# A change to a kernel

A Trainium2 kernel in raw Bass. Each change is traced through the code before it is run; then its result is given, and at the end why.

## The inputs

From the reference program:

~~~python
kernel_name = 'mk_seq_preln_d1_jaxref_r8_38cda3'
_drawn_inputs = setup_inputs
def setup_inputs(seed: int=0):
    np.random.seed(seed)
    _w = jnp.asarray
    def _L0_attn_setup():
        import jax, jax.numpy as jnp
        import numpy as np
        HEADS, D_MODEL, D_V = (16, 128, 64)
        D_K = D_MODEL // HEADS
        key = jax.random.key(seed)
        k1, k2, k3, k4, k5 = jax.random.split(key, 5)
        B, T = (2, 256)
        s = 1.0 / np.sqrt(D_MODEL)
        return {'x': jax.random.normal(k1, (B, T, D_MODEL), dtype=jnp.float32), 'Wq': jax.random.normal(k2, (D_MODEL, HEADS * D_K), dtype=jnp.float32) * s, 'Wk': jax.random.normal(k3, (D_MODEL, HEADS * D_K), dtype=jnp.float32) * s, 'Wv': jax.random.normal(k4, (D_MODEL, HEADS * D_V), dtype=jnp.float32) * s, 'Wo': jax.random.normal(k5, (HEADS * D_V, D_MODEL), dtype=jnp.float32) * (1.0 / np.sqrt(HEADS * D_V))}
    _L0_attn_in = _L0_attn_setup()
    def _L0_ffn_setup():
        import jax, jax.numpy as jnp
        import numpy as np
        NUM_EXPERTS = 8
        EXPERT_CAPACITY = 2.0
        key = jax.random.key(seed)
        k1, k2, k3, k4 = jax.random.split(key, 4)
        B, T, C, H, E = (4, 512, 128, 512, NUM_EXPERTS)
        x = jax.random.normal(k1, (B, T, C), jnp.float32)
        gate_w = jax.random.normal(k2, (C, E), jnp.float32) * 0.02
        w1 = jax.random.normal(k3, (E, C, H), jnp.float32) * 0.02
        w2 = jax.random.normal(k4, (E, H, C), jnp.float32) * 0.02
        return {'x': x, 'gate_w': gate_w, 'w1': w1, 'w2': w2}
    _L0_ffn_in = _L0_ffn_setup()
    _d = {'L0_attn_x': _L0_attn_in['x'], 'L0_attn_Wq': _L0_attn_in['Wq'], 'L0_attn_Wk': _L0_attn_in['Wk'], 'L0_attn_Wv': _L0_attn_in['Wv'], 'L0_attn_Wo': _L0_attn_in['Wo'], 'L0_ffn_gate_w': _L0_ffn_in['gate_w'], 'L0_ffn_w1': _L0_ffn_in['w1'], 'L0_ffn_w2': _L0_ffn_in['w2']}
    _x0 = _d['L0_attn_x']
    _d['L0_attn_x'] = jax.random.normal(jax.random.fold_in(jax.random.key(seed), 1), (16, 256, 128), dtype=_x0.dtype)
    del _x0
    return _d
def setup_inputs(seed=0):
    import zlib
    import numpy as np
    out = dict(_drawn_inputs(seed))
    spreads = {}
    factors = {'L0_ffn_gate_w': 5.358, 'L0_ffn_w1': 4.79, 'L0_ffn_w2': 4.711}
    for name, (base, spread) in spreads.items():
        noise = np.random.default_rng([zlib.crc32(name.encode()), seed]).standard_normal(out[name].shape)
        drawn = base * np.exp(spread * noise) if base else spread * noise
        out[name] = jnp.asarray(drawn.astype(out[name].dtype))
    for name, factor in factors.items():
        out[name] = (out[name] * factor).astype(out[name].dtype)
    return out
~~~

## The kernel

This version passes the check below. Parts that the changes do not touch are left out, as marked.

~~~python
import numpy as np
import concourse.bass as bass
from concourse import mybir
from contextlib import ExitStack
F32 = mybir.dt.float32
F32R = mybir.dt.float32r
BF16 = mybir.dt.bfloat16
U32 = mybir.dt.uint32
ALU = mybir.AluOpType
ACT = mybir.ActivationFunctionType
AX = mybir.AxisListType
P = 128
B, T, D = 16, 256, 128
TB = T // P
H, DK, DV = 16, 8, 64
HG = 4
G = H // HG
ROWS = P // HG
HALF = P // 2
UNITS = B * G
E, FF = 8, 512
# ... lines 22 to 25 left out
RING = 2
def has(index, n):
    return not isinstance(index, int) or 0 <= index < n
def await_count(engine, sem, count):
    if not isinstance(count, int) or count > 0:
        engine.wait_ge(sem, count)
def bcast(ap, axis, n):
    ap = ap.unsqueeze(axis)
    shape = list(ap.shape)
    shape[axis] = n
    return ap.broadcast_to(shape)
def f32(ap):
    return ap.bitcast(F32)
def block_kernel(nc, x, w_q, w_k, w_v, w_o, gate_w, w1, w2, out):
    x_tiles = x.rearrange("b (t p) d -> p (b t) d", p=P)
    out_tiles = out.rearrange("b (t p) d -> p (b t) d", p=P)
    with ExitStack() as ctx:
        def sb(name, shape, dt=F32, scope=ctx):
            return scope.enter_context(nc.sbuf_tensor(name, shape, dt))
        def sem(name, scope=ctx):
            return scope.enter_context(nc.semaphore(name))
        x_all = sb("x_all", [P, B * TB, D])
        xg_hi = sb("xg_hi", [P, B * TB, D], F32R)
        xg_lo = sb("xg_lo", [P, B * TB, D], F32R)
        gate_logit = sb("gate_logit", [P, B * TB, E])
        ident = sb("ident", [P, P])
        w1_raw = sb("w1_raw", [P, E, FF])
        with nc.sbuf_tensor("k_diag_even", [P, G, HG, T], F32R) as k_diag_even:
            pass
        w2_sb = sb("w2_sb", [P, E, HC, D])
        experts_loaded = sem("experts_loaded")
        attention(nc, x_tiles, w_q, w_k, w_v, w_o, gate_w, w1, w2,
                  x_all, xg_hi, xg_lo, gate_logit, ident, w1_raw, w2_sb, k_diag_even, experts_loaded)
        experts(nc, out_tiles, x_all, xg_hi, xg_lo, gate_logit, ident, w1_raw, w2_sb,
                experts_loaded)
def attention(nc, x_tiles, w_q, w_k, w_v, w_o, gate_w, w1, w2,
              x_all, xg_hi, xg_lo, gate_logit, ident, w1_raw, w2_sb, k_diag_even, experts_loaded):
    with ExitStack() as ctx:
        def sb(name, shape, dt=F32):
            return ctx.enter_context(nc.sbuf_tensor(name, shape, dt))
# ... lines 66 to 69 left out
        wqk_raw = sb("wqk_raw", [P, 2, H * DK])
        wv_raw = sb("wv_raw", [P, H * DV])
        wqk_hi = sb("wqk_hi", [P, 2, H * DK], F32R)
        wqk_lo = sb("wqk_lo", [P, 2, H * DK], F32R)
        wv_hi = sb("wv_hi", [P, H * DV], F32R)
        wv_lo = sb("wv_lo", [P, H * DV], F32R)
        wo_sb = sb("wo_sb", [P, H * DV // P, D])
        gate_sb = sb("gate_sb", [P, E])
# ... lines 78 to 87 left out
        mv1 = sb("mv1", [P, TB, 2])
        var1 = sb("var1", [P, TB])
        rstd1 = sb("rstd1", [P, TB])
        xn1 = sb("xn1", [P, TB, D])
        bn6b = sb("bn6b", [P, TB, 6])
        mv2 = sb("mv2", [P, TB, 2])
        var2 = sb("var2", [P, TB])
        rstd2 = sb("rstd2", [P, TB])
        xn2 = sb("xn2", [P, TB, D])
        xn2T = sb("xn2T", [P, T])
# ... lines 98 to 104 stand in the diff
        k_diag = [k_diag_even, sb("k_diag_odd", [P, G, HG, T], F32R)]
        q_rows = nc.dram_tensor("q_rows", [H, 4, DK, T], F32).ap()
        k_rows = nc.dram_tensor("k_rows", [H, 4, DK, T], F32).ap()
        neg_max = sb("neg_max", [P, RING, 2, HG])
        sums = sb("sums", [P, RING, 2, HG])
        inv = sb("inv", [P, RING, 2, HG])
        prob = [sb(f"prob{r}", [P, HG * 3 * P]) for r in range(RING)]
        probn = [sb(f"probn{r}", [P, HG * 3 * P]) for r in range(RING)]
        probT = [sb(f"probT{r}", [P, HG * 3 * P]) for r in range(RING)]
        s0_ps = ps("s0_ps", [P, HG, P])
        s1_ps = ps("s1_ps", [P, HG, T])
        t_ps = [ps(f"t_ps{r}", [P, 512]) for r in range(RING)]
        ctx_ps = ps("ctx_ps", [P, 2, T])
        misc_ps = [ps(f"misc_ps{r}", [P, 512]) for r in range(RING)]
# ... lines 119 to 122 left out
        wo_loaded = sem("wo_loaded")
# ... lines 124 to 127 left out
        w_hi = sem("w_hi")
        w_lo = sem("w_lo")
# ... lines 130 to 132 left out
        rstd1_done = sem("rstd1_done")
        xn1_ready = sem("xn1_ready")
        xT_done = sem("xT_done")
        xT_hi_done = sem("xT_hi_done")
        xT_ready = sem("xT_ready")
        qk_done = sem("qk_done")
        qk_hi_done = sem("qk_hi_done")
        qk_lo_done = sem("qk_lo_done")
# ... lines 141 to 143 left out
        v_ready = sem("v_ready")
# ... lines 145 to 147 left out
        max1 = sem("max1")
        exp0 = sem("exp0")
        exp1 = sem("exp1")
        filled0 = sem("filled0")
        inv0 = sem("inv0")
        inv1 = sem("inv1")
        normed = sem("normed")
        t_done = sem("t_done")
        t_act = sem("t_act")
        t_dve = sem("t_dve")
        ctx_done = sem("ctx_done")
        ctx_ready = sem("ctx_ready")
        wo_done = sem("wo_done")
        x1_ready = sem("x1_ready")
        bn2_done = sem("bn2_done")
        stats2 = sem("stats2")
        var2_done = sem("var2_done")
        rstd2_done = sem("rstd2_done")
        xn2_ready = sem("xn2_ready")
        x2T_done = sem("x2T_done")
        x2T_ready = sem("x2T_ready")
        xg_hi_done = sem("xg_hi_done")
        xg_lo_done = sem("xg_lo_done")
        gate_done = sem("gate_done")
        gate_ready = sem("gate_ready")
# ... lines 173 to 176 left out
        def store_rows(engine, source, rows):
            w, to, copies = rows
            for copy in copies:
                engine.dma_start(to[:, copy, :, :], f32(source[:, w, :])).then_inc(qk_stored, 16)
# ... lines 181 to 190 left out
        def _(sp):
            def load_x(i):
                part = slice(XPARTS[i] * TB, XPARTS[i + 1] * TB)
                sp.dma_start(x_all[:, part, :], x_tiles[:, part, :]).then_inc(x_loaded[i], 16)
# ... lines 195 to 197 left out
            sp.dma_start(wv_raw[:, :], w_v).then_inc(wv_loaded, 16)
            load_x(1)
            sp.dma_start(wo_sb[:, :, :], w_o.rearrange("(c p) n -> p c n", p=P)).then_inc(wo_loaded, 16)
            sp.dma_start(gate_sb[:, :], gate_w).then_inc(wo_loaded, 16)
            for b in range(B):
                sp.wait_ge(qk_hi_done, b + 1)
                await_count(sp, qk_loaded, QK_LOADS * b)
                store_rows(sp, qk_hi, Q_HI)
                if b > 0:
                    store_rows(sp, qk_hi, K_HI)
                sp.wait_ge(qk_lo_done, b + 1)
                store_rows(sp, qk_lo, Q_LO)
                if b > 0:
                    store_rows(sp, qk_lo, K_LO)
# ... lines 212 to 214 left out
                await_count(sp, s1_done, G * (b - 1))
                sp.dma_start(f32(qT[b % RING][:, :, :]),
                             q_rows.rearrange("(j i) r d t -> (i r d) j t", j=G)).then_inc(qk_loaded, 16)
                for i in range(HG):
                    sp.dma_start(f32(k_diag[b % RING][i * ROWS:(i + 1) * ROWS, :, i, :]),
                                 k_rows.rearrange("(j i) r d t -> i (r d) j t", j=G)[i]).then_inc(qk_loaded, 16)
# ... lines 221 to 225 left out
            sp.wait_ge(s1_done, G * (B - 1))
            sp.dma_start(w2_sb[:, :, :, :], w2.rearrange("e (k p) c -> p e k c", p=P)).then_inc(experts_loaded, 16)
        @block.gpsimd
        def _(pool):
            nc.gpsimd.memset(ident[:, :], 0.0).then_inc(consts, 1)
# ... lines 231 to 235 left out
            for m in (ident, ident_bf):
# ... lines 237 to 264 left out
                                            fill=MASKED, base=-at, pattern=[[0, HALF]], channel_multiplier=1).then_inc(halves, 1)
                    nc.gpsimd.affine_select(out=half_rows[:, 1, lower], in_=half_rows[:, 1, lower], compare_op=ALU.not_equal,
                                            fill=1.0, base=-at, pattern=[[0, HALF]], channel_multiplier=1).then_inc(halves, 1)
                    nc.gpsimd.affine_select(out=half_rows[:, 1, upper], in_=half_rows[:, 1, upper], compare_op=ALU.not_equal,
                                            fill=0.0, base=-at, pattern=[[0, HALF]], channel_multiplier=1).then_inc(halves, 1)
                    pool.wait_ge(halves, 7 if at < HALF else 10)
                nc.gpsimd.memset(f32(k_diag[1][:, :, :, :]), 0.0).then_inc(zeroed, 1)
# ... lines 272 to 284 stand in the diff
                        pool.wait_ge(var1_done, b + 3)
                        nc.gpsimd.tensor_tensor(rstd1[:, :], var1[:, :], neg_half[:, :], ALU.pow).then_inc(rstd1_done, 1)
                        if isinstance(b, int) and b == -2:
                            zeros_and_masks()
                    if j == 0 and has(b - 2, B):
                        pool.wait_ge(stats2, b - 1)
# ... lines 291 to 296 stand in the diff
                            probn[r][:, HG * P:].rearrange("p (i k) -> p i k", i=HG),
                            prob[r][:, HG * P:].rearrange("p (i k) -> p i k", i=HG),
                            bcast(inv[:, r, 1, :], 2, T), ALU.mult).then_inc(normed, 1)
            batches(pool, batch)
        @block.scalar
        def _(act):
            act.wait_ge(wqk_loaded, 32)
            for w in range(2):
                nc.scalar.activation(wqk_hi[:, w, :], wqk_raw[:, w, :], ACT.Copy,
                                     scale=(DK ** -0.5 if w == 0 else 1.0)).then_inc(w_hi, 1)
            def exps(r, block_, scores, keys, first, done):
                for i in range(HG):
                    last = nc.scalar.activation(
                        prob[r][:, first + i * keys:first + (i + 1) * keys], scores[:, i, :], ACT.Exp,
                        bias=neg_max[:, r, block_, i:i + 1], accum_out=sums[:, r, block_, i:i + 1])
                last.then_inc(done, 1)
            def batch(b, par):
# ... lines 314 to 337 stand in the diff
                            store_rows(act, qk_hi, K_HI)
                            act.wait_ge(wv_loaded, 16)
# ... lines 340 to 345 stand in the diff
                        act.wait_ge(v_done, w + 1)
# ... lines 347 to 356 stand in the diff
            batches(act, batch)
        @block.vector
        def _(dve):
            def norm_stats(src, bn, mv, bn_done, bn_count, stats_done):
                nc.vector.memset(holds_wait[:, :], 0.0)
                for tb in range(TB):
                    last = nc.vector.bn_stats(bn[:, tb, :], src(tb))
                last.then_inc(bn_done, 1)
                dve.wait_ge(bn_done, bn_count)
                nc.vector.memset(holds_wait[:, :], 0.0)
                for tb in range(TB):
                    last = nc.vector.bn_aggr(mv[:, tb, :], bn[:, tb, :])
                last.then_inc(stats_done, 1)
            def norm(dst, src, mv, rstd, done):
                for tb in range(TB):
                    last = nc.vector.tensor_scalar(dst[:, tb, :], src(tb), mv[:, tb, 0:1], rstd[:, tb:tb + 1],
                                                   ALU.subtract, ALU.mult)
                last.then_inc(done, 1)
            def split_qk_weights():
                dve.wait_ge(w_hi, 2)
                nc.vector.scalar_tensor_tensor(out=wqk_lo[:, 0, :], in0=wqk_raw[:, 0, :], scalar=DK ** -0.5,
                                               in1=f32(wqk_hi[:, 0, :]), op0=ALU.mult, op1=ALU.subtract).then_inc(w_lo, 1)
                nc.vector.tensor_tensor(wqk_lo[:, 1, :], wqk_raw[:, 1, :], f32(wqk_hi[:, 1, :]),
                                        ALU.subtract).then_inc(w_lo, 1)
            def batch(b, par):
                for j in range(G):
                    u = b * G + j
                    r1, r2, rm = (j + 1) % RING, j % RING, (j + 1) % RING
                    if has(u + 1, UNITS):
# ... lines 386 to 406 stand in the diff
                        dve.wait_ge(exp0, u + 2)
                        nc.vector.reciprocal(inv[:, r1, 0, :], sums[:, r1, 0, :]).then_inc(inv0, 1)
                    if has(u + 2, UNITS) and has(u + 1, UNITS):
                        nc.vector.tensor_copy(s0_ps[:, :, :], bcast(causal[:, :], 1, HG)).then_inc(filled0, 1)
                    if j == 0 and has(b + 2, B):
                        if isinstance(b, int) and b < 0:
                            dve.wait_ge(x_loaded[b + 2], 16)
                        if isinstance(b, int) and b == 2:
# ... lines 415 to 446 stand in the diff
                        nc.vector.tensor_copy(probT[rm][:, 1024:1536], t_ps[rm][:, :]).then_inc(t_dve, 1)
                    if has(u + 2, UNITS):
# ... lines 449 to 461 stand in the diff
            batches(dve, batch)
        @block.tensor
        def _(pe):
            pe.wait_ge(consts2, 3)
            def split_product(out_, w_h, w_l, x_h, x_l):
# ... lines 467 to 478 stand in the diff
                    r1, r2, rm = (j + 1) % RING, j % RING, (j + 1) % RING
                    if has(u + 1, UNITS):
                        q, kb = (j + 1) % G, par if j < 3 else 1 - par
                        if isinstance(u, int) and u == -1:
                            pe.wait_ge(halves, 10)
                        await_count(pe, exp1, u + 1)
                        tiles = ((slice(0, HALF), 0), (slice(HALF, P), 2))
                        for rows, i in tiles:
                            nc.tensor.matmul(s1_ps[:, i:i + 2, :], qT[kb][rows, q, P:T], k_diag[kb][rows, q, i:i + 2, :],
                                             start=True, stop=False, skip_group_check=True)
                        for half in range(2):
                            cols = slice(P + half * HALF, P + (half + 1) * HALF)
                            for rows, i in tiles:
                                last = nc.tensor.matmul(s1_ps[:, i:i + 2, cols], half_rows[rows, half, :],
# ... lines 493 to 500 stand in the diff
                        q0 = probn[rm][:, 0:HG * P].rearrange("p (i k) -> p i k", i=HG)
                        q1 = probn[rm][:, HG * P:].rearrange("p (i k) -> p i k", i=HG)
                        for f in range(2):
                            await_count(pe, *((t_act, w * 2) if f == 0 else (t_dve, w)))
                            t = t_ps[rm if f == 0 else 1 - rm][:, :].rearrange("p (i q) -> p i q", i=2)
                            for i in range(2):
# ... lines 507 to 512 stand in the diff
                        pe.wait_ge(t_act, w * 2 + 2)
                        pe.wait_ge(t_dve, w + 1)
                        pe.wait_ge(v_ready, w - g + 2 * (g // 2) + 2)
                        await_count(pe, ctx_ready, w)
                        pt = probT[r2]
                        for pair in range(2):
                            for kb in range(TB):
                                for half in range(2):
                                    i = 2 * pair + half
                                    h = g * HG + i
                                    rhs = (pt[:, i * T:(i + 1) * T] if kb == 0 else
                                           pt[:, HG * T + i * P:HG * T + (i + 1) * P])
                                    last = nc.tensor.matmul(ctx_ps[half * DV:(half + 1) * DV, pair, kb * P:T],
# ... lines 526 to 541 stand in the diff
                        if isinstance(u, int) and u == -2:
                            pe.wait_ge(w_hi, 3)
                            pe.wait_ge(w_lo, 3)
# ... lines 545 to 561 stand in the diff
                            pe.wait_ge(qk_loaded, QK_LOADS * (b + 2))
                        await_count(pe, filled0, u + 2)
                        if isinstance(u, int) and u == -2:
# ... lines 565 to 597 stand in the diff
        def sb(name, shape, dt=F32):
            return ctx.enter_context(nc.sbuf_tensor(name, shape, dt))
        def ps(name, shape):
            return ctx.enter_context(nc.psum_tensor(name, shape, F32))
        def sem(name):
            return ctx.enter_context(nc.semaphore(name))
        TILES = B * TB
        EP = E // 2
# ... lines 606 to 609 left out
        LAST = B - QB
        w1_hi = sb("w1_hi", [P, E, FF], F32R)
        w1_lo = sb("w1_lo", [P, E, FF], F32R)
        neg_top = sb("neg_top", [P, TILES])
        shifted = sb("shifted", [P, TILES, E])
        total = sb("total", [P, TILES])
        inv_total = sb("inv_total", [P, TILES])
        probs = sb("probs", [P, TB, B, E])
        left = sb("left", [P, T])
# ... lines 619 to 626 left out
        col_no = sb("col_no", [P, T], BF16)
        toks = [sb(f"toks{r}", [P, LB, E * CAP], BF16) for r in range(RING)]
        pick = [sb(f"pick{r}", [P, TB, E * CAP], F32R) for r in range(RING)]
        xin_hi = [sb(f"xin_hi{r}", [P, E, QB, CAP], F32R) for r in range(RING)]
        xin_lo = [sb(f"xin_lo{r}", [P, E, QB, CAP], F32R) for r in range(RING)]
        hT = [w1_raw[:, r * EP:(r + 1) * EP, :].rearrange("p (h a) (k n) -> p h (a k) n", h=2, n=QB * CAP)
              for r in range(RING)]
        y_sb = [sb(f"y_sb{r}", [P, QB, D]) for r in range(RING)]
        y_parts = [sb(f"y_parts{r}", [P, QB, EP, 2, D], F32R) for r in range(RING)]
        place = [sb(f"place{r}", [P, EP, T], F32R) for r in range(RING)]
        tok_rows = nc.dram_tensor("tok_rows", [P, CAP], BF16).ap()
        pick_hi_ps = [ps(f"pick_hi_ps{r}", [P, E, CAP]) for r in range(RING)]
        pick_lo_ps = [ps(f"pick_lo_ps{r}", [P, E, CAP]) for r in range(RING)]
        h_ps = [ps(f"h_ps{r}", [P, 2, QB * CAP]) for r in range(RING)]
        y_ps = ps("y_ps", [P, QB, D])
        out_ps = ps("out_ps", [P, TB, 2, D])
        last_place = [part[:, :, :].rearrange("p t (a n) -> p (t a) n", a=2) for part in pick]
        last_out_ps = [to[:, :, :].rearrange("p (t a e) s -> p t a (e s)", t=TB, a=2)
                       for to in (*pick_hi_ps, *pick_lo_ps)]
# ... lines 646 to 680 left out
        def _(sp):
# ... lines 682 to 685 left out
            for i in range(LOADS):
                await_count(sp, pick_ready, (i - 1) * LB)
                sp.dma_start(toks[i % RING][:, :, :],
                             bcast(rows[i * LB:(i + 1) * LB, :], 0, P)).then_inc(toks_loaded[i], 16)
            with sp.Fori(0, B) as b:
                sp.wait_ge(out_ready, b + 1)
                sp.dma_start(out_tiles[:, bass.ds(b * TB, TB), :], x_all[:, bass.ds(b * TB, TB), :]).then_inc(stored, 16)
            sp.wait_ge(stored, 16 * B)
        @block.gpsimd
        def _(pool):
# ... lines 696 to 700 left out
            for ep in range(EP):
                pair = slice(2 * ep, 2 * ep + 2)
                pool.wait_ge(w1_hi_done, ep + 1)
                nc.gpsimd.tensor_tensor(w1_lo[:, pair, :], w1_raw[:, pair, :], f32(w1_hi[:, pair, :]),
                                        ALU.subtract).then_inc(w1_ready, 1)
            for m in range(B):
                parts = y_parts[m // QB % RING]
                pool.wait_ge(y_hi_ready, m + 1)
                nc.gpsimd.tensor_tensor(parts[:, :, m % EP, 1, :], y_sb[m % RING][:, :, :],
                                        f32(parts[:, :, m % EP, 0, :]), ALU.subtract).then_inc(y_lo_ready, 1)
        @block.scalar
        def _(act):
# ... lines 713 to 715 left out
            for ep in range(EP):
                pair = slice(2 * ep, 2 * ep + 2)
                nc.scalar.activation(w1_hi[:, pair, :], w1_raw[:, pair, :], ACT.Copy).then_inc(w1_hi_done, 1)
            def split_y(m):
                act.wait_ge(y_ready, m + 1)
                await_count(act, out_done, (m // QB - 1) * QB)
                nc.scalar.activation(y_parts[m // QB % RING][:, :, m % EP, 0, :], y_sb[m % RING][:, :, :],
                                     ACT.Copy).then_inc(y_hi_ready, 1)
            for n in STEPS:
                b = n + 4
                if has(b, B):
                    act.wait_ge(pick_done, b + 1)
                    await_count(act, h_done, (b // QB - 1) * 16)
                    nc.scalar.activation(xin_hi[b // QB % RING][:, :, b % QB, :], pick_hi_ps[b % RING][:, :, :],
                                         ACT.Copy).then_inc(xin_hi_ready, 1)
                m = n - 2
                if has(n, B):
                    if n < RING:
                        act.wait_ge(w1_ready, EP // RING * (n + 1))
                    await_count(act, y_done, n - 1)
# ... lines 736 to 744 left out
        def _(dve):
# ... lines 746 to 774 left out
            nc.vector.tensor_copy(tok_twice[:, :, :], bcast(at, 1, 2)).then_inc(twice_ready, 1)
            nc.vector.tensor_copy(prob_twice[:, :, :],
                                  bcast(top8[:, :, :].rearrange("p k s -> p (k s)"), 1, 2)).then_inc(twice_ready, 1)
            dve.wait_ge(twiceT_done, 1)
            for to, source in ((slot_tok, h_ps[1][:, 0, 0:P]), (slot_prob, h_ps[1][:, 0, P:2 * P])):
                by_pair = source.rearrange("p (b ep h) -> p h ep b", b=B, h=2)
                for half in range(2):
                    rows = slice(half * CAP, (half + 1) * CAP)
                    nc.vector.tensor_copy(to[rows, :, :], by_pair[rows, half, :, :]).then_inc(slots_ready, 1)
            dve.wait_ge(numbered, 2)
            def picks(b):
                if has(b, B):
                    if b % LB == 0:
                        dve.wait_ge(toks_loaded[b // LB], 16)
                    await_count(dve, pick_done, b - 1)
# ... lines 790 to 807 left out
            for n in STEPS:
                picks(n + 5)
                b = n + 4
                if has(b, B):
                    dve.wait_ge(pick_done, b + 1)
                    await_count(dve, h_done, (b // QB - 1) * 16)
# ... lines 814 to 818 left out
                if has(b, B - RING):
                    await_count(dve, out_done, b - 1)
# ... lines 821 to 826 left out
                if has(m, B):
# ... lines 828 to 830 left out
                    await_count(dve, y_lo_ready, m - 1)
                    chances = slot_prob[:, m % EP, m // QB * QB:(m // QB + 1) * QB]
                    nc.vector.tensor_tensor(y_sb[m % RING][:, :, :], y_ps[:, :, :], bcast(chances, 2, D),
                                            ALU.mult).then_inc(y_ready, 1)
# ... lines 835 to 837 left out
        def _(pe):
            def out_product(b, pairs):
                for tb in range(TB):
                    for ep in pairs:
                        last = nc.tensor.matmul(out_ps_of(b)[:, tb, :, :], place_of(b)[:, ep, tb * P:(tb + 1) * P],
                                                y_parts[b // QB % RING][:, b % QB, ep, :, :],
                                                start=(ep == 0 and (b < LAST or tb == 0)), stop=(ep == EP - 1),
                                                skip_group_check=b >= LAST)
# ... lines 846 to 852 left out
            nc.tensor.transpose(h_ps[1][:, 0, P:2 * P], prob_twice[:, :, :].rearrange("p h s -> p (h s)"),
                                ident[:, :]).then_inc(twiceT_done, 1)
            for n in STEPS:
                b = n + 4
                if has(b, B):
                    pe.wait_ge(pick_ready, b + 1)
                    await_count(pe, xin_hi_ready, b - 1)
                    await_count(pe, xin_lo_ready, b - 1)
# ... lines 861 to 865 left out
                if has(n, B):
# ... lines 867 to 873 left out
                    for k in range(4):
                        e = 2 * (n % EP) + k // 2
                        await_count(pe, h_ready, 4 * n + k - 1)
                        for c in range(2):
# ... lines 878 to 880 left out
                            to = h_ps[k % 2][:, c, :]
# ... lines 882 to 886 left out
                if has(b, LAST):
                    pe.wait_ge(place_ready, b + 1)
                    pe.wait_ge(y_lo_ready, (b // QB + 1) * EP)
                    await_count(pe, out_ready, b)
                    out_product(b, range(EP)).then_inc(out_done, 1)
                m = n - 1
                if has(m, B):
                    pe.wait_ge(h_ready, 4 * (m + 1))
                    await_count(pe, y_ready, m)
# ... lines 896 to 927 left out
~~~

## The check

Each version is built for the chip and then run in the instruction-level simulator with its race detector on. The run must end, and the outputs must be finite and agree with the reference within bounds. A version can fail by a data race, a semaphore race, a deadlock, NaN or inf, wrong values, a read of memory that it has not written, or a refusal by the build. The simulator fills memory that was never written with NaN and refuses most reads of bytes that still belong to an earlier tile. The race detector takes semaphore waits and drains, with what follows from them, as order. Queue order serves between TensorE's matmuls and transposes, except in the row-tile case below; on another engine it does not order a compute instruction's write after an earlier compute instruction's read, whatever the distance. It also counts as data races, when nothing orders them, two engines on one PSUM bank and 32-partition quadrant, reads included; two matmuls from different row tiles of one tiling mode into one bank and quadrant; and two Pool instructions in which different Q7 cores both read or both write the same 16 partitions, the cores being counted from each operand's start partition. A wait on an engine's compute instruction covers its earlier compute instructions. Most reads of SBUF or PSUM bytes last written under another tensor's name are refused, padding included.

## Change 1, to the kernel above

~~~diff
--- before.py
+++ after.py
@@ -98,7 +98,7 @@
         xT_hi = [sb(f"xT_hi{r}", [P, T], F32R) for r in range(RING)]
         xT_lo = [sb(f"xT_lo{r}", [P, T], F32R) for r in range(RING)]
         v_sb = [sb(f"v_sb{r}", [P, TB, H * DV]) for r in range(RING)]
-        ctxT = [sb(f"ctxT{r}", [P, H * DV // P, T]) for r in range(RING)]
+        ctxT = [sb(f"ctxT{r}", [P, 2, T]) for r in range(RING)]
         qk_hi = sb("qk_hi", [P, 2, T], F32R)
         qk_lo = sb("qk_lo", [P, 2, T], F32R)
         qT = [sb(f"qT{r}", [P, G, T], F32R) for r in range(RING)]
@@ -272,13 +272,6 @@
             def batch(b, par):
                 for j in range(G):
                     u, r = b * G + j, j % RING
-                    if has(u, UNITS):
-                        pool.wait_ge(inv0, u + 1)
-                        await_count(pool, t_done, (u - 1) * 3)
-                        nc.gpsimd.tensor_tensor(
-                            probn[r][:, 0:HG * P].rearrange("p (i k) -> p i k", i=HG),
-                            prob[r][:, 0:HG * P].rearrange("p (i k) -> p i k", i=HG),
-                            bcast(inv[:, r, 0, :], 2, P), ALU.mult).then_inc(normed, 1)
                     if j == 1 and has(b + 2, B):
                         pool.wait_ge(stats1, b + 3)
                         nc.gpsimd.tensor_tensor(var1[:, :], mv1[:, :, 1], eps_sb[:, :], ALU.add).then_inc(var1_done, 1)
@@ -291,6 +284,13 @@
                         nc.gpsimd.tensor_tensor(var2[:, :], mv2[:, :, 1], eps_sb[:, :], ALU.add).then_inc(var2_done, 1)
                         pool.wait_ge(var2_done, b - 1)
                         nc.gpsimd.tensor_tensor(rstd2[:, :], var2[:, :], neg_half[:, :], ALU.pow).then_inc(rstd2_done, 1)
+                    if has(u, UNITS):
+                        pool.wait_ge(inv0, u + 1)
+                        await_count(pool, t_done, (u - 1) * 3)
+                        nc.gpsimd.tensor_tensor(
+                            probn[r][:, 0:HG * P].rearrange("p (i k) -> p i k", i=HG),
+                            prob[r][:, 0:HG * P].rearrange("p (i k) -> p i k", i=HG),
+                            bcast(inv[:, r, 0, :], 2, P), ALU.mult).then_inc(normed, 1)
                     if has(u, UNITS):
                         pool.wait_ge(inv1, u + 1)
                         nc.gpsimd.tensor_tensor(
@@ -314,24 +314,17 @@
                 for j in range(G):
                     u = b * G + j
                     r1, r2, rm = (j + 1) % RING, j % RING, (j + 1) % RING
-                    if j == 3 and has(b + 2, B):
-                        act.wait_ge(xT_done, b + 3)
-                        nc.scalar.activation(xT_hi[par][:, :], misc_ps[0][:, 0:T], ACT.Copy).then_inc(xT_hi_done, 1)
                     if has(u + 1, UNITS):
                         act.wait_ge(max0, u + 2)
                         await_count(act, normed, u * 2)
                         exps(r1, 0, s0_ps, P, 0, exp0)
-                    if has(u - 1, UNITS):
-                        act.wait_ge(t_done, (u - 1) * 3 + 1)
-                        await_count(act, ctx_done, u - 2)
-                        nc.scalar.activation(probT[rm][:, 0:512], t_ps[rm][:, :], ACT.Copy).then_inc(t_act, 1)
-                    if has(u + 1, UNITS):
-                        act.wait_ge(max1, u + 2)
-                        exps(r1, 1, s1_ps, T, HG * P, exp1)
+                    if j == 2 and has(b + 2, B):
+                        act.wait_ge(xT_done, b + 3)
+                        nc.scalar.activation(xT_hi[par][:, :], misc_ps[0][:, 0:T], ACT.Copy).then_inc(xT_hi_done, 1)
                     if j == 3 and has(b + 2, B):
                         act.wait_ge(qk_done, b + 3)
                         await_count(act, qk_stored, QK_STORES * (b + 2))
-                        nc.scalar.activation(qk_hi[:, :, :], misc_ps[1][:, :].rearrange("p (a t) -> p a t", a=2),
+                        nc.scalar.activation(qk_hi[:, :, :], misc_ps[0][:, :].rearrange("p (a t) -> p a t", a=2),
                                              ACT.Copy).then_inc(qk_hi_done, 1)
                         if isinstance(b, int) and b == -2:
                             act.wait_ge(qk_hi_done, 1)
@@ -340,6 +333,16 @@
                             nc.scalar.activation(wv_hi[:, :], wv_raw[:, :], ACT.Copy).then_inc(w_hi, 1)
                             act.wait_ge(qk_lo_done, 1)
                             store_rows(act, qk_lo, K_LO)
+                    if has(u - 1, UNITS):
+                        act.wait_ge(t_done, (u - 1) * 3 + 1)
+                        await_count(act, ctx_done, u - 2)
+                        nc.scalar.activation(probT[rm][:, 0:512], t_ps[rm][:, :], ACT.Copy).then_inc(t_act, 1)
+                    if has(u + 1, UNITS):
+                        act.wait_ge(max1, u + 2)
+                        exps(r1, 1, s1_ps, T, HG * P, exp1)
+                    if has(u - 1, UNITS):
+                        act.wait_ge(t_done, (u - 1) * 3 + 2)
+                        nc.scalar.activation(probT[rm][:, 512:1024], t_ps[1 - rm][:, :], ACT.Copy).then_inc(t_act, 1)
                     if has(u + 2, UNITS):
                         w, q = u + 2, (j + 2) % G
                         vb = par if j < 2 else 1 - par
@@ -347,10 +350,7 @@
                         await_count(act, ctx_done, w - q - G)
                         nc.scalar.activation(v_sb[vb][:, q % 2, (q // 2) * 512:(q // 2 + 1) * 512],
                                              misc_ps[0][:, :], ACT.Copy).then_inc(v_ready, 1)
-                    if has(u - 1, UNITS):
-                        act.wait_ge(t_done, (u - 1) * 3 + 2)
-                        nc.scalar.activation(probT[rm][:, 512:1024], t_ps[1 - rm][:, :], ACT.Copy).then_inc(t_act, 1)
-                    if j == 2 and has(b - 2, B):
+                    if j == 1 and has(b - 2, B):
                         act.wait_ge(xn2_ready, b - 1)
                         nc.scalar.activation(xg_hi[:, bass.ds((b - 2) * TB, TB), :], xn2[:, :, :],
                                              ACT.Copy).then_inc(xg_hi_done, 1)
@@ -386,21 +386,9 @@
                         dve.wait_ge(s1_done, u + 2)
                         nc.vector.tensor_reduce(out=neg_max[:, r1, 1, :], in_=s1_ps[:, :, :], axis=AX.X,
                                                 op=ALU.max, negate=True).then_inc(max1, 1)
-                    if j == 0 and has(b - 3, B):
-                        dve.wait_ge(gate_done, b - 2)
-                        nc.vector.tensor_copy(gate_logit[:, bass.ds((b - 3) * TB, TB), :],
-                                              misc_ps[0][:, 0:TB * E].rearrange("p (t e) -> p t e", t=TB)).then_inc(gate_ready, 1)
-                    if j == 2 and has(b - 2, B):
-                        dve.wait_ge(x2T_done, b - 1)
-                        await_count(dve, gate_done, b - 2)
-                        nc.vector.tensor_copy(xn2T[:, :], misc_ps[1][:, 0:T]).then_inc(x2T_ready, 1)
-                    if j == 3 and has(b + 2, B):
-                        dve.wait_ge(xT_hi_done, b + 3)
-                        nc.vector.tensor_tensor(xT_lo[par][:, :], misc_ps[0][:, 0:T], f32(xT_hi[par][:, :]),
-                                                ALU.subtract).then_inc(xT_ready, 1)
                     if j == 3 and has(b - 1, B):
                         tiles = bass.ds((b - 1) * TB, TB)
-                        dve.wait_ge(wo_done, b)
+                        dve.wait_ge(wo_done, b * G)
                         nc.vector.tensor_tensor(x_all[:, tiles, :], misc_ps[1][:, 0:T].rearrange("p (t d) -> p t d", t=TB),
                                                 x_all[:, tiles, :], ALU.add).then_inc(x1_ready, 1)
                     if has(u + 1, UNITS):
@@ -415,32 +403,49 @@
                             for i in range(2, len(XPARTS) - 1):
                                 dve.wait_ge(x_loaded[i], 16)
                         norm_stats(lambda tb: x_all[:, (b + 2) * TB + tb, :], bn6, mv1, bn1_done, b + 3, stats1)
-                    if j == 1 and has(b - 2, B):
+                    if j == 1 and isinstance(b, int) and b == -2:
+                        split_qk_weights()
+                    if j == 1 and has(b + 2, B):
+                        dve.wait_ge(rstd1_done, b + 3)
+                        await_count(dve, xT_done, b + 2)
+                        norm(xn1, lambda tb: x_all[:, (b + 2) * TB + tb, :], mv1, rstd1, xn1_ready)
+                    if j == 3 and has(b - 1, B):
+                        dve.wait_ge(x1_ready, b)
+                        await_count(dve, rstd2_done, b - 1)
+                        norm_stats(lambda tb: x_all[:, (b - 1) * TB + tb, :], bn6b, mv2, bn2_done, b, stats2)
+                    if j == 0 and has(b - 2, B):
                         dve.wait_ge(rstd2_done, b - 1)
                         await_count(dve, x2T_done, b - 2)
                         await_count(dve, xg_lo_done, b - 2)
                         norm(xn2, lambda tb: x_all[:, (b - 2) * TB + tb, :], mv2, rstd2, xn2_ready)
-                    if j == 1 and isinstance(b, int) and b == -2:
-                        split_qk_weights()
+                    if j == 0 and has(b - 3, B):
+                        dve.wait_ge(gate_done, b - 2)
+                        nc.vector.tensor_copy(gate_logit[:, bass.ds((b - 3) * TB, TB), :],
+                                              misc_ps[0][:, 0:TB * E].rearrange("p (t e) -> p t e", t=TB)).then_inc(gate_ready, 1)
+                    if j == 1 and has(b - 2, B):
+                        dve.wait_ge(x2T_done, b - 1)
+                        await_count(dve, gate_done, b - 2)
+                        nc.vector.tensor_copy(xn2T[:, :], misc_ps[0][:, 0:T]).then_inc(x2T_ready, 1)
                     if j == 2 and has(b + 2, B):
-                        dve.wait_ge(rstd1_done, b + 3)
-                        await_count(dve, xT_done, b + 2)
-                        norm(xn1, lambda tb: x_all[:, (b + 2) * TB + tb, :], mv1, rstd1, xn1_ready)
-                    if j == 3 and has(b - 2, B):
+                        dve.wait_ge(xT_hi_done, b + 3)
+                        nc.vector.tensor_tensor(xT_lo[par][:, :], misc_ps[0][:, 0:T], f32(xT_hi[par][:, :]),
+                                                ALU.subtract).then_inc(xT_ready, 1)
+                    if j == 3 and has(b + 2, B):
+                        dve.wait_ge(qk_hi_done, b + 3)
+                        nc.vector.tensor_tensor(qk_lo[:, :, :], misc_ps[0][:, :].rearrange("p (a t) -> p a t", a=2),
+                                                f32(qk_hi[:, :, :]), ALU.subtract).then_inc(qk_lo_done, 1)
+                        if isinstance(b, int) and b == -2:
+                            dve.wait_ge(w_hi, 3)
+                            nc.vector.tensor_tensor(wv_lo[:, :], wv_raw[:, :], f32(wv_hi[:, :]), ALU.subtract).then_inc(w_lo, 1)
+                    if j == 2 and has(b - 2, B):
                         dve.wait_ge(xg_hi_done, b - 1)
                         tiles = bass.ds((b - 2) * TB, TB)
                         nc.vector.tensor_tensor(xg_lo[:, tiles, :], xn2[:, :, :], f32(xg_hi[:, tiles, :]),
                                                 ALU.subtract).then_inc(xg_lo_done, 1)
-                    if j == 3 and has(b - 1, B):
-                        dve.wait_ge(x1_ready, b)
-                        await_count(dve, rstd2_done, b - 1)
-                        norm_stats(lambda tb: x_all[:, (b - 1) * TB + tb, :], bn6b, mv2, bn2_done, b, stats2)
                     if has(u - 2, UNITS):
-                        cb = par if j >= 2 else 1 - par
-                        g = (j - 2) % G
                         dve.wait_ge(ctx_done, u - 1)
-                        await_count(dve, wo_done, b - 1 if j >= 2 else b - 2)
-                        nc.vector.tensor_copy(ctxT[cb][:, 2 * g:2 * g + 2, :], ctx_ps[:, :, :]).then_inc(ctx_ready, 1)
+                        await_count(dve, wo_done, u - 3)
+                        nc.vector.tensor_copy(ctxT[r2][:, :, :], ctx_ps[:, :, :]).then_inc(ctx_ready, 1)
                     if has(u - 1, UNITS):
                         dve.wait_ge(t_done, (u - 1) * 3 + 3)
                         await_count(dve, ctx_done, u - 2)
@@ -449,13 +454,6 @@
                         dve.wait_ge(s0_done, u + 3)
                         nc.vector.tensor_reduce(out=neg_max[:, r2, 0, :], in_=s0_ps[:, :, :], axis=AX.X,
                                                 op=ALU.max, negate=True).then_inc(max0, 1)
-                    if j == 3 and has(b + 2, B):
-                        dve.wait_ge(qk_hi_done, b + 3)
-                        nc.vector.tensor_tensor(qk_lo[:, :, :], misc_ps[1][:, :].rearrange("p (a t) -> p a t", a=2),
-                                                f32(qk_hi[:, :, :]), ALU.subtract).then_inc(qk_lo_done, 1)
-                        if isinstance(b, int) and b == -2:
-                            dve.wait_ge(w_hi, 3)
-                            nc.vector.tensor_tensor(wv_lo[:, :], wv_raw[:, :], f32(wv_hi[:, :]), ALU.subtract).then_inc(w_lo, 1)
                     if has(u + 1, UNITS):
                         dve.wait_ge(exp1, u + 2)
                         nc.vector.reciprocal(inv[:, r1, 1, :], sums[:, r1, 1, :]).then_inc(inv1, 1)
@@ -467,12 +465,6 @@
                 nc.tensor.matmul(out_, w_h, x_h, start=True, stop=False)
                 nc.tensor.matmul(out_, w_h, x_l, start=False, stop=False)
                 return nc.tensor.matmul(out_, w_l, x_h, start=False, stop=True)
-            def wo_product(to, context, tb):
-                chunks = H * DV // P
-                for c in range(chunks):
-                    last = nc.tensor.matmul(to[:, tb * D:(tb + 1) * D], context[:, c, tb * P:(tb + 1) * P],
-                                            wo_sb[:, c, :], start=(c == 0), stop=(c == chunks - 1))
-                return last
             def batch(b, par):
                 for j in range(G):
                     u = b * G + j
@@ -493,8 +485,16 @@
                                                         bcast(half_masks[rows, half, :], 1, 2),
                                                         start=False, stop=(half == 1), skip_group_check=True)
                         last.then_inc(s1_done, 1)
-                    if j == 3 and has(b - 1, B):
-                        wo_product(misc_ps[1], ctxT[1 - par], 1).then_inc(wo_done, 1)
+                    if j == 3 and has(b + 2, B):
+                        if isinstance(b, int) and b == -2:
+                            pe.wait_ge(w_hi, 2)
+                            pe.wait_ge(w_lo, 2)
+                        pe.wait_ge(xT_ready, b + 3)
+                        await_count(pe, v_ready, u + 2)
+                        for w in range(2):
+                            last = split_product(misc_ps[0][:, w * T:(w + 1) * T], wqk_hi[:, w, :], wqk_lo[:, w, :],
+                                                 xT_hi[par][:, :], xT_lo[par][:, :])
+                        last.then_inc(qk_done, 1)
                     if has(u - 1, UNITS):
                         w = u - 1
                         pe.wait_ge(normed, w * 2 + 2)
@@ -507,6 +507,25 @@
                                 nc.tensor.transpose(t[:, i, 0:P], q0[:, 2 * f + i, :], ident[:, :])
                                 last = nc.tensor.transpose(t[:, i, P:T], q1[:, 2 * f + i, 0:P], ident[:, :])
                             last.then_inc(t_done, 1)
+                    if j == 0 and has(b - 3, B):
+                        pe.wait_ge(x2T_ready, b - 2)
+                        pe.wait_ge(v_ready, u + 2 if has(u + 1, UNITS) else UNITS)
+                        for tb in range(TB):
+                            last = nc.tensor.matmul(misc_ps[0][:, tb * E:(tb + 1) * E], xn2T[:, tb * P:(tb + 1) * P],
+                                                    gate_sb[:, :], start=True, stop=True)
+                        last.then_inc(gate_done, 1)
+                    if j == 1 and has(b - 2, B):
+                        pe.wait_ge(xn2_ready, b - 1)
+                        pe.wait_ge(v_ready, u + 2 if has(u + 1, UNITS) else UNITS)
+                        for tb in range(TB):
+                            last = nc.tensor.transpose(misc_ps[0][:, tb * P:(tb + 1) * P], xn2[:, tb, :], ident[:, :])
+                        last.then_inc(x2T_done, 1)
+                    if j == 2 and has(b + 2, B):
+                        pe.wait_ge(xn1_ready, b + 3)
+                        await_count(pe, v_ready, u + 2)
+                        for tb in range(TB):
+                            last = nc.tensor.transpose(misc_ps[0][:, tb * P:(tb + 1) * P], xn1[:, tb, :], ident[:, :])
+                        last.then_inc(xT_done, 1)
                     if has(u - 2, UNITS):
                         w, g = u - 2, (j - 2) % G
                         vb = par if j >= 2 else 1 - par
@@ -526,16 +545,26 @@
                                                             v_sb[vb][:, kb, h * DV:(h + 1) * DV], rhs,
                                                             start=(kb == 0), stop=(kb == 1))
                         last.then_inc(ctx_done, 1)
-                    if j == 3 and has(b + 2, B):
-                        if isinstance(b, int) and b == -2:
-                            pe.wait_ge(w_hi, 2)
-                            pe.wait_ge(w_lo, 2)
-                        pe.wait_ge(xT_ready, b + 3)
-                        await_count(pe, x1_ready, b if has(b - 1, B) else 0)
-                        for w in range(2):
-                            last = split_product(misc_ps[1][:, w * T:(w + 1) * T], wqk_hi[:, w, :], wqk_lo[:, w, :],
-                                                 xT_hi[par][:, :], xT_lo[par][:, :])
-                        last.then_inc(qk_done, 1)
+                    if has(u - 3, UNITS):
+                        w, g = u - 3, (j - 3) % G
+                        pe.wait_ge(ctx_ready, w + 1)
+                        if g == 0:
+                            await_count(pe, x1_ready, b)
+                        if isinstance(u, int) and w == 0:
+                            pe.wait_ge(wo_loaded, 32)
+                        for tb in range(TB):
+                            for c in range(2):
+                                last = nc.tensor.matmul(misc_ps[1][:, tb * D:(tb + 1) * D], ctxT[rm][:, c, tb * P:(tb + 1) * P],
+                                                        wo_sb[:, 2 * g + c, :], start=(g == 0 and tb == 0 and c == 0),
+                                                        stop=(g == G - 1 and c == 1), skip_group_check=True)
+                        last.then_inc(wo_done, 1)
+                    if has(u - 1, UNITS):
+                        w = u - 1
+                        pe.wait_ge(t_act, w * 2 + 1)
+                        t = t_ps[rm][:, :].rearrange("p (i q) -> p i q", i=HG)
+                        for i in range(HG):
+                            last = nc.tensor.transpose(t[:, i, :], q1[:, i, P:T], ident[:, :])
+                        last.then_inc(t_done, 1)
                     if has(u + 2, UNITS):
                         w, q = u + 2, (j + 2) % G
                         xb = par if j < 2 else 1 - par
@@ -545,17 +574,16 @@
                         await_count(pe, v_ready, w)
                         if j == 0:
                             await_count(pe, gate_ready, b - 2 if has(b - 3, B) else 0)
+                        if j == 1:
+                            await_count(pe, x2T_ready, b - 1 if has(b - 2, B) else 0)
+                        if j == 2 and has(b + 2, B):
+                            pe.wait_ge(xT_ready, b + 3)
+                        if j == 3 and has(b + 2, B):
+                            pe.wait_ge(qk_lo_done, b + 3)
                         toks = slice((q % 2) * P, (q % 2 + 1) * P)
                         cols = slice((q // 2) * 512, (q // 2 + 1) * 512)
                         split_product(misc_ps[0][:, :], xT_hi[xb][:, toks], xT_lo[xb][:, toks],
                                       wv_hi[:, cols], wv_lo[:, cols]).then_inc(v_done, 1)
-                    if has(u - 1, UNITS):
-                        w = u - 1
-                        pe.wait_ge(t_act, w * 2 + 1)
-                        t = t_ps[rm][:, :].rearrange("p (i q) -> p i q", i=HG)
-                        for i in range(HG):
-                            last = nc.tensor.transpose(t[:, i, :], q1[:, i, P:T], ident[:, :])
-                        last.then_inc(t_done, 1)
                     if has(u + 2, UNITS):
                         q, kb = (j + 2) % G, par if j < 2 else 1 - par
                         if j == 2:
@@ -565,33 +593,6 @@
                             nc.tensor.matmul(s0_ps[:, :, :], ident_bf[:, :], bcast(causal[:, :], 1, HG), start=True, stop=True)
                         nc.tensor.matmul(s0_ps[:, :, :], qT[kb][:, q, 0:P], k_diag[kb][:, q, :, 0:P], start=False, stop=True,
                                          skip_group_check=True).then_inc(s0_done, 1)
-                    extra = misc_ps[1]
-                    if j == 1 and has(b - 2, B):
-                        pe.wait_ge(xn2_ready, b - 1)
-                        await_count(pe, qk_lo_done, b + 2 if has(b + 1, B) else B)
-                        for tb in range(TB):
-                            last = nc.tensor.transpose(extra[:, tb * P:(tb + 1) * P], xn2[:, tb, :], ident[:, :])
-                        last.then_inc(x2T_done, 1)
-                    if j == 2 and has(b - 1, B):
-                        pe.wait_ge(ctx_ready, b * G)
-                        await_count(pe, x2T_ready, b - 1)
-                        await_count(pe, qk_lo_done, b + 2 if has(b + 1, B) else B)
-                        if isinstance(b, int) and b == 1:
-                            pe.wait_ge(wo_loaded, 32)
-                        wo_product(extra, ctxT[1 - par], 0)
-                    if j == 2 and has(b + 2, B):
-                        pe.wait_ge(xn1_ready, b + 3)
-                        await_count(pe, v_ready, u + 3)
-                        for tb in range(TB):
-                            last = nc.tensor.transpose(misc_ps[0][:, tb * P:(tb + 1) * P], xn1[:, tb, :], ident[:, :])
-                        last.then_inc(xT_done, 1)
-                    if j == 3 and has(b - 2, B):
-                        pe.wait_ge(x2T_ready, b - 1)
-                        pe.wait_ge(v_ready, u + 3 if has(u + 2, UNITS) else UNITS)
-                        for tb in range(TB):
-                            last = nc.tensor.matmul(misc_ps[0][:, tb * E:(tb + 1) * E], xn2T[:, tb * P:(tb + 1) * P],
-                                                    gate_sb[:, :], start=True, stop=True)
-                        last.then_inc(gate_done, 1)
             batches(pe, batch)
 def experts(nc, out_tiles, x_all, xg_hi, xg_lo, gate_logit, ident, w1_raw, w2_sb, experts_loaded):
     with ExitStack() as ctx:
~~~

### Trace

1. The hunks, in order.
 - ctxT shrinks from [P, 8, T] to [P, 2, T] per slot.
 - Pool: the block-0 `normed` product moves below the rstd1 and rstd2 work.
 - Act: xT_hi moves to j == 2. qk_hi reads misc_ps[0] and moves ahead of probT. The second probT copy precedes the v evacuation. xg_hi moves to j == 1.
 - DVE: x1 waits `wo_done, b * G`. xn1 moves to j == 1 and xn2 to j == 0, with the gate evacuation placed after xn2. xn2T moves to j == 1 from misc_ps[0], xT_lo to j == 2, xg_lo to j == 2, and qk_lo reads misc_ps[0]. ctxT is per unit.
 - PE: `wo_product` is removed and a per-unit Wo accumulation in misc_ps[1] is added. qk, gate, x2T and xT all go to misc_ps[0]. The v product gains waits, and the tail block is removed.

2. ctxT slots. DVE at u writes unit u-2 into `ctxT[r2]`, slot j%2. PE at u reads unit u-3 from `ctxT[rm]`, slot (j+1)%2. Unit u-3 was written at iteration u-1 in slot (j-1)%2, the same slot. At u=3, PE waits `ctx_ready` 1 and reads slot 0, which DVE wrote at u=2. For reuse, `await_count(dve, wo_done, u - 3)` covers unit u-4, the slot's last reader. Both directions are ordered.

3. Do the Wo partial sums survive in misc_ps[1]? Only g=0, tb=0, c=0 has `start`. It clears the bits of the whole bank, so tb=1's first write overwrites and later ones add, which agrees with the Trainium skill's PSUM page on first_mm. No other matmul now starts in that bank inside attention. Unit 4b-1 is multiplied at u=4b+2, so `wo_done` 4b arrives before x1 at j=3. The next g=0 product at j=3 waits `x1_ready, b`. Unit 63 falls at u=66, with x1 at u=67. Sums and reuse hold.

4. Pool order. At j=0 `stats2` b-1 comes from DVE's previous batch. At j=1 `stats1` b+3 comes from DVE j=0. DVE then waits `rstd1_done` b+3 at j=1, and Pool issues that before it needs inv0 of the same iteration. No cycle appears here.

5. Deadlock around misc_ps[0] at j=3, b=5 (u=23). PE s1 needs exp1 23, then qk needs xT_ready 8 (DVE, j=2) and v_ready 25 (Act, u=22). Act takes qk_hi after exp0 and DVE takes qk_lo; then PE's v waits `qk_lo_done` 8. Act reaches qk_hi without needing PE's later work. The qk_stored count concerns the previous batch's stores; the omitted SP lines are not guessed at. At b=-2, Act waits qk_lo_done 1, DVE gives it after qk_hi_done 1, and only then waits w_hi 3. That path advances too.

6. First trips for the shared bank. b=-2, j=2 is xT. j=3 is qk behind xT_ready 1. b=-1, j=2 is xT again, with xn1_ready 2 as its only effective wait. DVE issues that norm at u=-3, after qk_lo at u=-5, and qk_lo itself waited for qk_hi; a wait on a compute instruction covers that engine's earlier compute instructions, so the bank is free.

7. Middle trip, b=8. At j=0 gate writes misc_ps[0] after v_ready 34. DVE reads it and increments gate_ready to 6. v at j=0 waits `gate_ready, b - 2` = 6. At j=1 x2T waits v_ready 35, which Act can give only after that v. v waits x2T_ready 7. So what separates the gate evacuation from the x2T transposes is the v product in between, with its `gate_ready` wait.

8. Is that wait still present at the end? It sits inside `if has(u + 2, UNITS)`. At b=B=16, j=0, u=64 and u+2=66 is outside 0..63, so neither the v product nor the gate_ready wait exists. The gate block still runs, since has(13, 16) holds, and so does x2T at j=1, since has(14, 16) holds.

9. Orders before x2T at u=65. It waits `pe.wait_ge(xn2_ready, b - 1)` = 15 and v_ready 64.
 - xn2_ready 15 is incremented by DVE at u=64 in `norm(xn2, ...)`. The new code issues that before `dve.wait_ge(gate_done, b - 2)` and the `gate_logit` copy, so it does not cover the copy.
 - v_ready 64 comes from Act at u=61.
 PE's remaining waits after the u=64 gate matmuls are:
 - ctx of unit 62: t_act 126, t_dve 63, v_ready 64, ctx_ready 62;
 - Wo of unit 61: ctx_ready 62;
 - third transpose of unit 63: t_act 127.
 t_dve 63 and ctx_ready 62 are raised by DVE at u=63, before its gate copy at u=64. t_act 127 comes from Act after t_done and ctx_done counts, not from DVE's later copy. At u=65 s1 and the f transposes are absent, and x2T stands ahead of ctx. Nothing found waits for gate_ready 14.

10. The conflict is therefore DVE reading `misc_ps[0][:, 0:TB * E]` (columns 0 to 15) while PE transposes into `misc_ps[0][:, 0:128]` and onward, same bytes and same bank. The PSUM page of the Trainium skill counts a TensorE write against a VectorE read of one bank and quadrant as a collision. The pattern repeats at b=17: gate at j=0, x2T at j=1 with xn2_ready 16 raised ahead of the gate copy, and no v between. Removing the old tail took x2T out of misc_ps[1], where this pair did not meet.

11. Other places. xT_hi[par] rewritten at j=2: batch b's last v is at j=1, before xT_done on PE. xn2T is rewritten behind gate_done b-2, already given at j=0. xn2 is rewritten behind x2T_done and xg_lo_done b-2. probT reuse still waits ctx_done u-2. These hold.

12. Space falls, and the moved operands keep their engines and memories. No cycle was found, and the epilogue needs none of the missing lines to show the pair of step 9. An unordered read and write in the last batches is what the race detector should report; wrong gate logits would come only as its consequence. The forecast is a data race on misc_ps[0] at b=16.

Verdict before the run: it fails with a data race (chance of passing: 5 in 100).

### Result

The version failed with a data race.

~~~text
PsumBankConflict: PSUM bank conflict (core 0): PE WRITE(misc_ps0) and the earlier DVE READ(misc_ps0) both use PSUM bank 6, partitions 0-31, and nothing orders them: the earlier instruction is DVE instruction #784 and engine PE is only synchronized with DVE instructions through #783.
Prior Instruction I-2437 : DVE TensorCopy wait:S[gate_done]>=14 out=[dt.float32@gate_logit_set+208:[[256, 128], [1, 16]]] in=[dt.float32@misc_ps0_set:[[512, 128], [1, 16]]]  update:S[gate_ready]++1
Current Instruction I-4227 :  PE Matmult wait:S[v_ready]>=64 out=[dt.float32@misc_ps0_set:[[512, 128], [1, 128]]] in=[dt.float32@ident_set:[[128, 128], [1, 128]], dt.float32@xn2_set:[[256, 128], [1, 128]]] start_tensor_calc=True stop_tensor_calc=True is_transpose=True tile_size=(128, 128) tile_position=(0, 0) 
~~~

## Trying a fix

Step 9 found this: DVE #784 is the gate copy for b=16 with gate_done 14, PE knows DVE through #783, and its x2T transpose carries v_ready 64. PE must wait for gate_ready 14 there, and 15 at b=17; the v product's wait exists only with units left.

~~~diff
--- before.py
+++ after.py
@@ -517,4 +517,5 @@
                     if j == 1 and has(b - 2, B):
                         pe.wait_ge(xn2_ready, b - 1)
+                        await_count(pe, gate_ready, b - 2 if has(b - 3, B) else 0)
                         pe.wait_ge(v_ready, u + 2 if has(u + 1, UNITS) else UNITS)
                         for tb in range(TB):
~~~

The x2T transposes now follow the gate copy of j == 0 in every batch that has one, so b=16 and b=17 are closed; at b=2 no wait is made. DVE reaches that copy with gate_done given one iteration earlier on PE, so no cycle appears. Later gate products wait for x2T_ready, which covers the other direction. No space changes. What remains is a second fault that the first one hid, in the many moved waits or the left-out lines. Chance of passing: 86 in 100.

The patched version passed the check.

The pass confirms that the added wait orders DVE's gate copy before PE's x2T transposes; the patched version was not run on a chip. It cures the fault and keeps the change whole. In middle batches the wait repeats an order that PE already has from the v product, so no overlap is given up there. The same line serves b=17, which no run tested alone.

## Why change 1 failed

The rule comes from the check: two engines may not use one PSUM bank and quadrant unordered, and a semaphore does not cover what its engine issues after raising it.

The passing kernel put x2T in `misc_ps[1]`. Its next gate product in `misc_ps[0]` waited for `x2T_ready`, raised by DVE after the gate copy.

A chip is exposed too: if PE is already waiting on `xn2_ready`, copy and transposes can start together. The Trainium skill's PSUM page gives an error for overlapping accesses and mostly wrong data for the colliding reader, here the copy; a late copy would read overwritten logits (not run).

The trace in hindsight. The forecast was right. Steps 8 and 9 decided it, and both hold. One number is false, in step 5: "PE s1 needs exp1 23"; `await_count(pe, exp1, u + 1)` at u=23 gives 24, with no effect on the finding. Step 5 left the `qk_stored` counts open because SP lines are not printed, and the batch driver is not printed either; the message confirms that b=16 runs this way. The pass of the patched version settles, for the simulator, the doubts about deadlock, Wo sums and `ctxT` reuse.

To carry over. When several producers are moved into one PSUM bank and an intermediate product carries the wait between them, check the trips at the end where that product is guarded off. Check also whether the remaining semaphore is raised before or after the other engine's read.
